# A change to a kernel

A Trainium2 kernel in raw Bass. Each change is traced through the code before it is run; then its result is given, and at the end why.

## The inputs

The reference program's inputs, by name, type and shape:

~~~text
x: float32 [128, 64, 128]
ctx_1024: float32 [128, 64, 128]
mask_BxSxS2_ik1: int32 [128, 64, 64]
L0_attn_Wqkv_w: float32 [384, 128]
L0_attn_Wqkv_b: float32 [384]
L0_attn_out_w: float32 [128, 128]
L0_attn_out_b: float32 [128]
L0_attn_distance_decay: float32 [1]
L0_xattn_Wq: float32 [128, 128]
L0_xattn_bq: float32 [128]
L0_xattn_Wk: float32 [32, 128]
L0_xattn_bk: float32 [32]
L0_xattn_Wv: float32 [32, 128]
L0_xattn_bv: float32 [32]
L0_xattn_Wo: float32 [128, 128]
L0_xattn_bo: float32 [128]
L0_xattn_ln_g: float32 [128]
L0_xattn_ln_b: float32 [128]
L0_ffn_router_w: float32 [8, 128]
L0_ffn_router_b: float32 [8]
L0_ffn_W: float32 [8, 128, 256]
L0_ffn_V: float32 [8, 128, 256]
L0_ffn_W_out: float32 [8, 256, 128]
L1_attn_Wq: float32 [128, 1024]
L1_attn_Wk: float32 [128, 1024]
L1_attn_Wv: float32 [128, 1024]
L1_attn_Wo: float32 [1024, 128]
L1_attn_bo: float32 [128]
L1_xattn_w_cq: float32 [128]
L1_xattn_b_cq: float32 []
L1_xattn_w_c: float32 [128]
L1_xattn_b_c: float32 []
L1_xattn_w_q: float32 [128]
L1_xattn_b_q: float32 []
L1_xattn_W_l: float32 [128, 512]
L1_xattn_b_l: float32 [128]
L1_ffn_wr: float32 [128, 8]
L1_ffn_br: float32 [8]
L1_ffn_w1: float32 [8, 128, 512]
L1_ffn_b1: float32 [8, 512]
L1_ffn_w2: float32 [8, 512, 128]
L1_ffn_b2: float32 [8, 128]
~~~

## The kernel

This version passes the check below. Parts that the changes do not touch are left out, as marked.

~~~python
from contextlib import ExitStack, contextmanager
import numpy as np
import concourse.bass as bass
from concourse import mybir
F32 = mybir.dt.float32
BF16 = mybir.dt.bfloat16
I32 = mybir.dt.int32
U32 = mybir.dt.uint32
ALU = mybir.AluOpType
ACT = mybir.ActivationFunctionType
AX = mybir.AxisListType
P = 128
# ... lines 13 to 20 left out
CAP = 256
# ... lines 22 to 51 left out
def late(t, n):
    return not isinstance(t, int) or t >= n
# ... lines 54 to 189 left out
def small_head_attentions(nc, k):
# ... lines 191 to 195 left out
    with ExitStack() as c:
        def sb(n, shape, dt=F32):
            return c.enter_context(nc.sbuf_tensor(f"sa_{n}", shape, dt))
        def ps(n, shape):
            return c.enter_context(nc.psum_tensor(f"sa_{n}", shape, F32))
# ... lines 201 to 229 left out
        ps_y = ps("ps_y", [P, 512])
# ... lines 231 to 233 left out
        ot_ps, y_ps, xt_ps = (ps_y[:, n * P:(n + 1) * P] for n in range(3))
# ... lines 235 to 299 left out
        def _(pool):
# ... lines 301 to 338 left out
            def step(i, u, cross):
                for stage, behind in ((split_heads, 3), (add_bias, 8), (subtract_max, 4)):
                    n = i - behind
                    if has(n, ITEMS):
                        over = is_cross(n, cross)
                        stage(n, n - NT if over else n, (u - behind) % SLOTS, over)
# ... lines 345 to 348 left out
        def _(pe):
            pe.wait_ge(setup, 2)
            def x_transpose(n, t, v, cross):
# ... lines 352 to 356 left out
                pe.transpose(xt_ps, xn[:, v % 2], k.ident[:]).then_inc(xt_made, 1)
# ... lines 358 to 403 left out
            def p_transpose(n, t, v, cross):
# ... lines 405 to 408 left out
                for m in range(PAIRS):
                    if m % 4 == 0 and has(n + 2, ITEMS):
                        pe.wait_ge(bank_taken, 2 * (n + 2) + 1 + m // 4)
                    mm = pe.transpose(pt_ps[:, m], flat[:, m], k.ident[:])
# ... lines 413 to 424 left out
            def o_transpose(n, t, v, cross):
# ... lines 426 to 430 left out
                pe.transpose(ot_ps, o_sb[:, v % 2].rearrange("p h d -> p (h d)"), k.ident[:]).then_inc(ot_made, 1)
# ... lines 432 to 437 left out
            def step(i, u, cross):
                for stage, behind in ((scores, 4), (project, 2), (o_transpose, 9), (x_transpose, 1), (p_transpose, 6),
                                      (out_project, 9), (project_v, 2), (values, 7)):
                    n = i - behind
                    if has(n, ITEMS):
                        over = is_cross(n, cross)
                        stage(n, n - NT if over else n, (u - behind) % SLOTS, over)
            items(pe, step, 8)
        @block.scalar
        def _(act):
# ... lines 448 to 486 left out
            def step(i, u, cross):
                for stage, behind in ((k_copy, 2), (o_copy, 9), (x_copy, 1), (normalise, 0), (p_copy, 6), (v_copy, 2),
                                      (exponential, 5)):
                    n = i - behind
                    if has(n, ITEMS):
                        over = is_cross(n, cross)
                        stage(n, n - NT if over else n, (u - behind) % SLOTS, over)
# ... lines 494 to 501 left out
        def _(dve):
# ... lines 503 to 573 left out
            def step(i, u, cross):
                for stage, behind in ((weigh, 4), (invert, 8), (q_copy, 2), (divide, 8), (maximum, 4), (residual, 9),
                                      (aggregate, 10), (sums, 9)):
                    n = i - behind
                    if has(n, ITEMS):
                        over = is_cross(n, cross)
                        stage(n, n - NT if over else n, (u - behind) % SLOTS, over)
# ... lines 581 to 586 left out
def project_and_score(nc, k):
    NT = k.tiles
    NG = NT // GROUP
    with ExitStack() as c:
        def sb(n, shape, dt=F32):
            return c.enter_context(nc.sbuf_tensor(f"xp_{n}", shape, dt))
        def banks(n):
            return [c.enter_context(nc.psum_tensor(f"xp_{n}{u}", [P, GROUP, P], F32)) for u in range(2)]
# ... lines 595 to 600 left out
        ps_t, ps_y, ps_x, ps_l = banks("t"), banks("y"), banks("x"), banks("l")
# ... lines 602 to 623 left out
        def _(pe):
            def o_transpose(g):
                if g >= 2:
                    pe.wait_ge(ot_ready, g - 1)
                for n in range(GROUP):
                    mm = pe.transpose(ps_t[g % 2][:, n], k.o_all[:, g * GROUP + n], k.ident[:])
                mm.then_inc(ot_made, 1)
            def project(g):
# ... lines 632 to 634 left out
                for n in range(GROUP):
                    mm = pe.matmul(ps_y[g % 2][:, n], ot[:, g % 2, n], k.x_wo_centred[:], start=True, stop=True)
                mm.then_inc(y_made, 1)
            def x_transpose(g):
# ... lines 639 to 641 left out
                for n in range(GROUP):
                    mm = pe.transpose(ps_x[g % 2][:, n], k.x_res[:, g * GROUP + n], k.ident[:])
# ... lines 644 to 662 left out
        def _(act):
# ... lines 664 to 668 left out
            def x_copy(g):
# ... lines 670 to 672 left out
                act.copy(xt[:, g % 2], ps_x[g % 2][:]).then_inc(xt_ready, 1)
# ... lines 674 to 684 left out
        def _(dve):
            def residual(g):
# ... lines 687 to 690 left out
                for n in range(GROUP):
                    t = g * GROUP + n
                    op = dve.scalar_tensor_tensor(out=k.x_res[:, t], in0=ps_y[g % 2][:, n], scalar=k.o_scale[:, t:t + 1],
# ... lines 694 to 752 left out
def chosen_slots(nc, k, name, top, slots, xn_dram=None):
    NT = k.tiles
    NS = slots
    with ExitStack() as c:
        def sb(n, shape, dt=F32):
            return c.enter_context(nc.sbuf_tensor(f"{name}_{n}", shape, dt))
# ... lines 759 to 796 left out
        ps_l = c.enter_context(nc.psum_tensor(f"{name}_l", [P, 512], F32))
# ... lines 798 to 955 left out
def two_expert_ffn(nc, k):
    NT = k.tiles
    with ExitStack() as c:
        def sb(n, shape, dt=F32):
            return c.enter_context(nc.sbuf_tensor(f"m0_{n}", shape, dt))
# ... lines 961 to 970 left out
        ps_t = c.enter_context(nc.psum_tensor("m0_t", [P, 512], F32))
        ps_h = [c.enter_context(nc.psum_tensor(f"m0_h{n}", [P, 2, 2, CAP], F32)) for n in range(2)]
        ps_y = c.enter_context(nc.psum_tensor("m0_y", [P, 512], F32))
# ... lines 974 to 976 left out
        hid_ready, y_made, y_ready = sem("hid_ready"), sem("y_made"), sem("y_ready")
# ... lines 978 to 1001 left out
        def _(pe):
            def transposes(e):
                if e:
                    pe.wait_ge(xt_ready, e)
                for half in range(HALVES):
                    pe.wait_ge(gathered[HALVES * e + half], 16)
                    mm = pe.transpose(ps_t[:, half * P:(half + 1) * P], xg[:, HALVES * e + half], k.ident[:])
                mm.then_inc(xt_made, 1)
            def hidden(e):
                pe.wait_ge(xt_ready, e + 1)
                if e >= 2:
                    pe.wait_ge(hid_ready, e - 1)
                for n, weight in ((1, k.f0_v), (0, k.f0_w)):
                    for f in range(2):
                        mm = pe.matmul(ps_h[e % 2][:, n, f], weight[:, e, f * P:(f + 1) * P], xgt[:, e % 2],
                                       start=True, stop=True)
                mm.then_inc(h_made, 1)
            def output(e):
                pe.wait_ge(hid_ready, e + 1)
                if e:
                    pe.wait_ge(y_ready, e)
                for half in range(HALVES):
                    for f in range(2):
                        mm = pe.matmul(ps_y[:, half * P:(half + 1) * P], hid[:, e % 2, f, half * P:(half + 1) * P],
# ... lines 1026 to 1035 left out
        def _(act):
            for i in range(NE + 2):
# ... lines 1038 to 1042 left out
                if 1 <= i <= NE:
                    e = i - 1
                    act.wait_ge(h_made, e + 1)
                    if e >= 2:
                        act.wait_ge(hid_ready, e - 1)
                    act.activation(gate[:, e % 2], ps_h[e % 2][:, 1], ACT.Silu).then_inc(gate_ready, 1)
                if i >= 2:
                    e = i - 2
                    act.wait_ge(y_made, e + 1)
                    act.copy(y[:, HALVES * e:HALVES * (e + 1)].rearrange("p n c -> p (n c)"), ps_y[:, 0:CAP])\
# ... lines 1053 to 1061 left out
        def _(dve):
            for e in range(NE):
# ... lines 1064 to 1066 left out
                dve.tensor_tensor(hid[:, e % 2], ps_h[e % 2][:, 0], gate[:, e % 2], ALU.mult).then_inc(hid_ready, 1)
# ... lines 1068 to 1088 left out
def wide_head_attention(nc, k):
# ... lines 1090 to 1093 left out
    with ExitStack() as c:
        def sb(n, shape, dt=F32):
            return c.enter_context(nc.sbuf_tensor(f"wa_{n}", shape, dt))
        def ps(n, shape):
            return c.enter_context(nc.psum_tensor(f"wa_{n}", shape, F32))
# ... lines 1099 to 1178 left out
        def _(pool):
# ... lines 1180 to 1207 left out
            def step(i, u):
                for stage, behind in ((rotate(1), 2), (divide, 4), (add_bias, 5), (rotate(0), 1), (subtract_max, 3),
# ... lines 1210 to 1213 left out
                    if has(i - behind, NT):
                        stage(i - behind, (u - behind) % 2)
# ... lines 1216 to 1222 left out
        def _(pe):
            def x_transpose(i, t, v):
# ... lines 1225 to 1227 left out
                pe.transpose(ps_o[:, 1, 0], xn[:, v % 2], k.ident[:]).then_inc(xt_made, 1)
# ... lines 1229 to 1266 left out
            def p_transpose(i, t, v):
# ... lines 1268 to 1271 left out
                for m in range(PAIRS):
                    mm = pe.transpose(pt_ps[:, m], flat[:, m], k.ident[:])
# ... lines 1274 to 1296 left out
            def step(i, u):
                for stage, behind in ((project(0), 1), (out_project, 5), (x_transpose, 0), (scores, 3), (project(1), 1),
                                      (p_transpose, 4), (project_v, 2), (values, 4)):
                    if has(i - behind, NT):
                        stage(i, i - behind, (u - behind) % 4)
            pipeline(pe, NT, step, LAST, 4, 8)
        @block.scalar
        def _(act):
# ... lines 1305 to 1341 left out
            def step(i, u):
# ... lines 1343 to 1350 left out
                for stage, behind in ((o_copy, 5), (v_copy, 3), (normalise, 0), (x_copy, 0), (p_copy, 4), (exponential, 3)):
# ... lines 1352 to 1358 left out
                    if has(i - behind, NT):
                        stage(i - behind, (u - behind) % 4)
            pipeline(act, NT, step, LAST, 4, 40)
        @block.vector
        def _(dve):
# ... lines 1364 to 1415 left out
            def step(i, u):
                def when(stage, behind):
                    if has(i - behind, NT):
                        stage(i - behind, (u - behind) % 2)
# ... lines 1420 to 1448 left out
def context_scores(nc, k):
    NT = k.tiles
    NG = NT // GROUP
    with ExitStack() as c:
        def sb(n, shape, dt=F32):
            return c.enter_context(nc.sbuf_tensor(f"cs_{n}", shape, dt))
        def banks(n):
            return [c.enter_context(nc.psum_tensor(f"cs_{n}{u}", [P, 512], F32)) for u in range(2)]
# ... lines 1457 to 1466 left out
        ps_x, ps_s, ps_a = banks("x"), banks("s"), banks("a")
# ... lines 1468 to 1503 left out
        def _(pe):
            def x_transpose(g):
# ... lines 1506 to 1508 left out
                for n in range(GROUP):
                    xn_of = k.xn_first[:, g, n] if g < k.first_groups else xn[:, g % 2, n]
                    mm = pe.transpose(ps_x[g % 2][:, n * P:(n + 1) * P], xn_of, k.ident[:])
# ... lines 1512 to 1522 left out
            def att_transpose(g):
# ... lines 1524 to 1526 left out
                for pair in range(GROUP // 2):
                    mm = pe.transpose(ps_a[g % 2][:, pair * P:(pair + 1) * P],
                                      att[:, g % 2, 2 * pair:2 * pair + 2].rearrange("p n s -> p (n s)"), k.ident[:])
# ... lines 1530 to 1547 left out
        def _(act):
# ... lines 1549 to 1560 left out
            def x_copy(g):
                act.wait_ge(xt_made, g + 1)
                act.copy(k.xt_all[:, rows(g)].rearrange("p n c -> p (n c)"), ps_x[g % 2][:]).then_inc(xt_ready, 1)
# ... lines 1564 to 1622 left out
def context_mix(nc, k):
    NT = k.tiles
    NG = NT // GROUP
    with ExitStack() as c:
        def sb(n, shape, dt=F32):
            return c.enter_context(nc.sbuf_tensor(f"cm_{n}", shape, dt))
        def pair_of_banks(n):
            return c.enter_context(nc.psum_tensor(f"cm_{n}", [P, 2, 512], F32))
# ... lines 1631 to 1717 left out
        def _(pe):
            def row_weights_in():
                pe.transpose(ps_w[0:NT, 0:P], k.row_max[:], k.ident[:]).then_inc(m_made, 1)
            def row_weights_out():
                pe.wait_ge(w_ready, 1)
                pe.transpose(ps_w[:, P:P + NT], tw[:].rearrange("n b s -> n (b s)"), k.ident[0:NT, 0:NT]).then_inc(w_made, 1)
# ... lines 1724 to 1819 left out
                   .then_inc(x_added, 1)
                if g >= 2:
                    dve.wait_ge(scores_kept, g - 1)
                dve.tensor_tensor(by_pair(x_scores[:, g % 2]), z_ps[g % 2][:, :, :, P + NE:P + 2 * NE],
                                  k.ln_std[:, rows(g)].rearrange("p (h n) -> p h n", n=2).unsqueeze(3)
                                  .to_broadcast([P, 2, 2, NE]), ALU.mult).then_inc(x_scored, 1)
            def sums(g):
                dve.wait_ge(x_scored, g + 1)
                dve.tensor_tensor(by_pair(k.logits[:, rows(g)]), z_ps[g % 2][:, :, :, P:P + NE], by_pair(x_scores[:, g % 2]),
                                  ALU.add).then_inc(scores_kept, 1)
                dve.wait_ge(x_added, g + 1)
                for n in range(GROUP):
                    op = dve.bn_stats(halves[:, g * GROUP + n], k.x_res[:, g * GROUP + n])
                op.then_inc(summed, 1)
            row_weights()
            for i in range(NG + 2):
                if i >= 2:
                    residual(i - 2)
                    sums(i - 2)
                if k.first_groups <= i + 1 < NG:
                    add_up(i + 1)
                if i < NG:
                    by_mean(i)
            dve.wait_ge(scores_kept, NG)
            dve.tensor_tensor(k.logits[:], k.logits[:], bc(k.bl_scores[:], 1, NT), ALU.add).then_inc(bl_added, 1)
            dve.wait_ge(summed, NG)
            scales_from_halves(dve, k, halves[:], k.mean_var, k.ln_scale[:], k.ln_shift[:], from_halves, newton)
            dve.wait_ge(bl_added, 1)
            finish_scores(dve, k, k.f1_rb, scored)
def one_expert_ffn(nc, k, out_rows):
    NT = k.tiles
    NS = NT + NE - 1
    FF = 4
    DEEP = 8
    AHEAD = 5
    with ExitStack() as c:
        def sb(n, shape, dt=F32):
            return c.enter_context(nc.sbuf_tensor(f"m1_{n}", shape, dt))
        new_sem = c.enter_context(stage_semaphores(nc))
        def sem(n):
            return new_sem(f"m1_{n}")
        WIDTH = k.l1_ffn.shape[2]
        xg = sb("xg", [P, DEEP, 2 * P])
        wt = sb("wt", [P, 4, WIDTH])
        xt = sb("xt", [P, 4, P])
        hid = sb("hid", [P, 4, FF, P])
        xb = sb("xb", [P, 4, P])
        y = sb("y", [P, DEEP, P])
        w1, b1 = wt[:, :, 0:FF * P], wt[:, :, FF * P:FF * P + FF]
        w2 = wt[:, :, FF * P + FF:2 * FF * P + FF].rearrange("p b (f c) -> p b f c", c=P)
        b2 = wt[:, :, 2 * FF * P + FF:WIDTH]
        ps_x = [c.enter_context(nc.psum_tensor(f"m1_x{n}", [P, 512], F32)) for n in range(2)]
        ps_h = [c.enter_context(nc.psum_tensor(f"m1_h{n}", [P, FF, P], F32)) for n in range(4)]
        ps_y = [c.enter_context(nc.psum_tensor(f"m1_y{n}", [P, 512], F32)) for n in range(2)]
        gathered, scattered = k.gathered1, k.scattered1
        wt_ready, xt_made, xt_ready = (sem(n) for n in ("wt_ready", "xt_made", "xt_ready"))
        h_made, hid_ready, y_made, xb_ready, y_ready = (sem(n) for n in ("h_made", "hid_ready", "y_made", "xb_ready",
                                                                          "y_ready"))
        nc.scalar.preload_act_table(ACT.Gelu)
        block = c.enter_context(nc.Block())
        @block.gpsimd
        def _(pool):
            def gather(t):
                if t >= DEEP:
                    pool.wait_ge(xt_made, t - DEEP + 1)
                    pool.wait_ge(xb_ready, t - DEEP + 1)
                pool.indirect_dma_start(xg[:, t % DEEP], None, k.xx_rows,
                                        bass.IndirectOffsetOnAxis(ap=k.gather_idx[:, t:t + 1], axis=0))\
                    .then_inc(gathered[t % DEEP], 16)
            def scatter(t):
                pool.wait_ge(y_ready, t + 1)
                pool.indirect_dma_start(out_rows, bass.IndirectOffsetOnAxis(ap=k.scatter_idx[:, t:t + 1], axis=0),
                                        y[:, t % DEEP], None, bounds_check=NT * P - 1, oob_is_err=False)\
                    .then_inc(scattered[t % DEEP], 16)
            for i in range(NS + AHEAD + 3):
                if i < NS:
                    gather(i)
                if i >= AHEAD + 3:
                    scatter(i - AHEAD - 3)
            for n in range(DEEP):
# ... lines 1900 to 1922 stand in the diff
            def step(i, u):
                for stage, behind in ((transpose, 0), (hidden, 2), (output, 4)):
                    if has(i - behind, NS):
                        stage(i - behind, (u - behind) % DEEP)
            pipeline(pe, NS, step, 4, DEEP)
        @block.scalar
        def _(act):
            def x_copy(t, v):
                act.wait_ge(xt_made, t + 1)
                if late(t, 4):
                    act.wait_ge(h_made, t - 3)
                act.copy(xt[:, v % 4], ps_x[v % 2][:, 0:P]).then_inc(xt_ready, 1)
            def gelu(t, v):
                act.wait_ge(h_made, t + 1)
                if late(t, 4):
                    act.wait_ge(y_made, t - 3)
                for f in range(FF):
                    op = act.activation(hid[:, v % 4, f], ps_h[v % 4][:, f], ACT.Gelu, bias=b1[:, v % 4, f:f + 1])
                op.then_inc(hid_ready, 1)
            def step(i, u):
                for stage, behind in ((x_copy, 0), (gelu, 2)):
                    if has(i - behind, NS):
                        stage(i - behind, (u - behind) % DEEP)
            pipeline(act, NS, step, 2, DEEP)
        @block.vector
        def _(dve):
            def expert_of(t):
                return dve.value_load(k.tile_expert[0:1, t:t + 1], min_val=0, max_val=NE - 1)
            def copy_weights(t, expert):
                if t >= 4:
                    dve.wait_ge(hid_ready, t - 3)
                    dve.wait_ge(y_made, t - 3)
                    dve.wait_ge(xb_ready, t - 3)
                dve.tensor_reduce(wt[:, t % 4], k.l1_ffn[:, expert].unsqueeze(2), AX.X, ALU.max).then_inc(wt_ready, 1)
            def add_bias(t):
                dve.wait_ge(wt_ready, t + 1)
                dve.wait_ge(gathered[t % DEEP], 16 * (t // DEEP + 1))
                if t >= 4:
                    dve.wait_ge(y_ready, t - 3)
                dve.tensor_tensor(xb[:, t % 4], xg[:, t % DEEP, 0:P], b2[:, t % 4], ALU.add).then_inc(xb_ready, 1)
            def add_up(t):
                dve.wait_ge(xb_ready, t + 1)
                if t >= DEEP:
                    dve.wait_ge(scattered[t % DEEP], 16 * (t // DEEP))
                dve.wait_ge(y_made, t + 1)
                dve.tensor_tensor(y[:, t % DEEP], ps_y[t % 2][:, 0:P], xb[:, t % 4], ALU.add).then_inc(y_ready, 1)
            expert = expert_of(0)
            for i in range(NS + 4):
                if i < NS:
                    copy_weights(i, expert)
                if i + 1 < NS:
                    expert = expert_of(i + 1)
                if i >= 4:
                    add_up(i - 4)
                if i < NS:
                    add_bias(i)
def issue_loads(queue, loads, loaded):
    for tile, src in loads:
        queue.dma_start(tile, src).then_inc(loaded, 16)
def build(nc, a):
    NT = a["x"].shape[0]
    k = Kept(NT)
    with ExitStack() as outer:
        new_sem = outer.enter_context(stage_semaphores(nc))
        k.gathered0 = [new_sem(f"gathered0_{n}") for n in range(NE * CAP // P)]
        k.added0 = [new_sem(f"added0_{e}") for e in range(NE)]
        k.gathered1 = [new_sem(f"gathered1_{n}") for n in range(8)]
        k.scattered1 = [new_sem(f"scattered1_{n}") for n in range(8)]
        k.x_loaded = [new_sem(f"x_loaded{g}") for g in range(NT // GROUP)]
        k.ffn_loaded = new_sem("ffn_loaded")
        def res(n, shape, dt=F32, src=None, stack=outer, loads=None):
            t = stack.enter_context(nc.sbuf_tensor(n, shape, dt))
            if src is not None:
                loads.append((t[:], src))
            return t
        def rows(n):
            return a[n].to_broadcast([P, a[n].shape[1]])
        k.in_x, k.in_mask, k.in_ctx_t, k.in_dist, k.in_dd = a["x"], a["mask"], a["ctx_t"], a["dist"], a["dd"]
        k.in_ctx, k.xx_dram = a["ctx"], a["xx_dram"]
        k.xx_rows = k.xx_dram.rearrange("n p c -> (n p) c")
        k.choice_dram, k.xn_dram, k.w_dram = a["choice_dram"], a["xn_dram"], a["w_dram"]
        k.in_index, k.in_tile_number = a["index"], a["tile_number"]
        k.xn_rows = k.xn_dram.rearrange("n p c -> (n p) c")
        k.first_loads = []
        k.later_loads = []
        def first(n, shape, dt=F32, src=None):
            return res(n, shape, dt, src, outer, k.first_loads)
# ... lines 2010 to 2018 left out
        k.ident = first("ident", [P, P], src=a["ident"])
# ... lines 2020 to 2028 left out
        k.before = later("before", [P, P], BF16, src=a["before"])
# ... lines 2030 to 2103 left out
        FF = a["f1_w1"].shape[2]
# ... lines 2105 to 2123 left out
def _layout(v):
# ... lines 2125 to 2130 left out
    o["ident"] = np.eye(P, dtype=f)
# ... lines 2132 to 2212 left out
~~~

## The check

Each version is built for the chip and then run in the instruction-level simulator with its race detector on. The run must end, and the outputs must be finite and agree with the reference within bounds. A version can fail by a data race, a semaphore race, a deadlock, NaN or inf, wrong values, a read of memory that it has not written, or a refusal by the build. The simulator fills memory that was never written with NaN and refuses most reads of bytes that still belong to an earlier tile.

## Change 1, to the kernel above

~~~diff
--- before.py
+++ after.py
@@ -1900,23 +1900,27 @@
                 pool.wait_ge(scattered[n], 16 * len(range(n, NS, DEEP)))
         @block.tensor
         def _(pe):
+            def keep_on(room):
+                pe.matmul(room, k.ident[:], k.ident[:], start=True, stop=True)
             def transpose(t, v):
                 pe.wait_ge(gathered[v], 16 + 2 * (t - v))
                 if late(t, 2):
                     pe.wait_ge(xt_ready, t - 1)
                 pe.transpose(ps_x[v % 2][:, 0:P], xg[:, v, P:2 * P], k.ident[:]).then_inc(xt_made, 1)
             def hidden(t, v):
+                if late(t, 4):
+                    pe.wait_ge(hid_ready, t - 3)
+                keep_on(ps_h[v % 4][:, 0])
                 pe.wait_ge(xt_ready, t + 1)
                 pe.wait_ge(wt_ready, t + 1)
-                if late(t, 4):
-                    pe.wait_ge(hid_ready, t - 3)
                 for f in range(FF):
                     mm = pe.matmul(ps_h[v % 4][:, f], w1[:, v % 4, f * P:(f + 1) * P], xt[:, v % 4], start=True, stop=True)
                 mm.then_inc(h_made, 1)
             def output(t, v):
-                pe.wait_ge(hid_ready, t + 1)
                 if late(t, 2):
                     pe.wait_ge(y_ready, t - 1)
+                keep_on(ps_y[v % 2][:, 0:P])
+                pe.wait_ge(hid_ready, t + 1)
                 for f in range(FF):
                     mm = pe.matmul(ps_y[v % 2][:, 0:P], hid[:, v % 4, f], w2[:, v % 4, f], start=(f == 0), stop=(f == FF - 1))
                 mm.then_inc(y_made, 1)
~~~

### Trace

1. The diff, hunk by hunk.
- New helper `keep_on(room)`: one matmul of `k.ident[:]` by `k.ident[:]` into `room`, `start=True, stop=True`, no increment.
- `hidden`: the `hid_ready` wait (t - 3, from t = 4) moves to the front. `keep_on(ps_h[v % 4][:, 0])` follows it, then the `xt_ready` and `wt_ready` waits.
- `output`: the `y_ready` wait (t - 1, from t = 2) moves to the front. `keep_on(ps_y[v % 2][:, 0:P])` follows it, then `hid_ready` at t + 1.

2. Operand legality. `k.ident = first("ident", [P, P], ...)` has the default dtype F32, so both inputs are fp32 SBUF tiles of 128 by 128. `ps_h[n]` is `[P, FF, P]` F32, so `[:, 0]` is 128 columns. `ps_y[n][:, 0:P]` is also 128 columns. Each output is 512 bytes per partition inside one 2 KiB bank, fp32, from TensorE. The `_layout` function fills ident with `np.eye`, so the values are finite. The transposes earlier in this block already read `k.ident`, so no new reader comes before its load.

3. Is `ps_h[v % 4]` free when the dummy lands? Its last reader is `gelu(t - 4)`, whose fourth activation raises `hid_ready` to t - 3. ScalarE is strict FIFO, so the earlier three reads come before it.
- t = 0..3: four distinct banks, no previous reader in this phase.
- t = 4, v = 4: bank 0, wait `hid_ready` >= 1, so gelu(0) is finished.
- t = 9, v = 1: bank 1, wait 6, so gelu(5) is finished; 5 % 4 = 1.
- t = NS - 1: wait NS - 4, so gelu(NS - 5) is finished, same bank because DEEP = 8 is a multiple of 4.
The wait precedes `keep_on`, which closes the bank conflict too. Gelus t - 3 to t - 1 read the other three banks.

4. Is `ps_y[v % 2]` free? The reader is `add_up(t - 2)` on VectorE, which raises `y_ready` to t - 1. At t = 2 the wait is 1 and add_up(0) is done; at t = 9 it is 8 and add_up(7) is done; at the last trip it is NS - 2, after add_up(NS - 3). add_up(t - 1) may still run, but in the other bank. The moved wait sits above the dummy.

5. Could a consumer take the identity product for a result? `gelu(t)` waits for `h_made` >= t + 1 and `add_up(t)` for `y_made` >= t + 1. Both increments stay on the last real matmul, and the dummy has none, so the counts are unchanged.

6. Does the dummy leak into sums? In the Trainium skill's PSUM page a matmul with the first flag clears the written bits of its bank and quadrants and overwrites. In `hidden` the f = 0 matmul has `start=True` over the same 128 columns. In `output` f = 0 has `start=(f == 0)`, true, and f = 1..3 accumulate on it. MATMULs start and complete in program order, so the dummy lands first.

7. Does clearing a bank's bits break an open group? The preceding `output(t - 2)` in that bank ended with f = 3 and was read before the wait passed. `hidden(t - 4)` is likewise complete. `keep_on` never falls between the matmuls of a group; transposes use `ps_x`.

8. Early trips: hidden(0) runs at i = 2, after transpose(2), which waited for `xt_ready` >= 1. Formerly `wt_ready` >= 1, from VectorE, also stood before the first write to `ps_h[0]`. Could VectorE still read that bank from the preceding phase? The transposes of i = 0 already write PSUM before any VectorE wait here, and they depend on gathers. The phase opens a new `nc.Block()`; the ends of the earlier phases are left out. Output(0) at i = 4 comes after hidden(0), hence after `wt_ready` >= 1.

9. Deadlock or semaphore race? Each real matmul group needs the same set of waits as before, only in another order, and nothing is incremented between them. In `output`, `y_ready` >= t - 1 needs add_up(t - 2), which needs `y_made` >= t - 1 from output(t - 2), already issued. In `hidden`, `hid_ready` >= t - 3 needs gelu(t - 4), fed by hidden(t - 4). No cycle appears, and every threshold is unchanged.

10. Weighing. The operands are legal, results are overwritten, and counts are kept. The riskiest access is the dummy into `ps_y[v % 2]` before `hid_ready`; `pe.wait_ge(y_ready, t - 1)` above it closes it. A small doubt remains over the first use of `ps_h[0]` across the phase boundary. The forecast is a pass.

Verdict before the run: it passes the check (chance of passing: 94 in 100).

### Result

The version passed the check. It also gave the right result on a Trainium2 chip.

## Why change 1 passed

A near version failed with a data race:

~~~text
PsumBankConflict: PSUM bank conflict (core 0): Activation READ(m1_x0) and the earlier PE WRITE(m1_x0) both use PSUM bank 0, partitions 0-31, and nothing orders them: the earlier instruction is PE instruction #12879 and engine Activation is only synchronized with PE instructions through #12874.
Prior Instruction I-20710 :  PE Matmult out=[dt.float32@m1_x0_set+128:[[512, 128], [1, 128]]] in=[dt.float32@ident_set:[[128, 128], [1, 128]], dt.float32@ident_set:[[128, 128], [1, 128]]] start_tensor_calc=True stop_tensor_calc=True tile_size=(128, 128) tile_position=(0, 0) 
[cut]
~~~

From that version to this one:

~~~diff
--- before.py
+++ after.py
@@ -1901,4 +1901,6 @@
         @block.tensor
         def _(pe):
+            def keep_on(room):
+                pe.matmul(room, k.ident[:], k.ident[:], start=True, stop=True)
             def transpose(t, v):
                 pe.wait_ge(gathered[v], 16 + 2 * (t - v))
@@ -1907,26 +1909,24 @@
                 pe.transpose(ps_x[v % 2][:, 0:P], xg[:, v, P:2 * P], k.ident[:]).then_inc(xt_made, 1)
             def hidden(t, v):
+                if late(t, 4):
+                    pe.wait_ge(hid_ready, t - 3)
+                keep_on(ps_h[v % 4][:, 0])
                 pe.wait_ge(xt_ready, t + 1)
                 pe.wait_ge(wt_ready, t + 1)
-                if late(t, 4):
-                    pe.wait_ge(hid_ready, t - 3)
                 for f in range(FF):
                     mm = pe.matmul(ps_h[v % 4][:, f], w1[:, v % 4, f * P:(f + 1) * P], xt[:, v % 4], start=True, stop=True)
                 mm.then_inc(h_made, 1)
             def output(t, v):
-                pe.wait_ge(hid_ready, t + 1)
                 if late(t, 2):
                     pe.wait_ge(y_ready, t - 1)
+                keep_on(ps_y[v % 2][:, 0:P])
+                pe.wait_ge(hid_ready, t + 1)
                 for f in range(FF):
                     mm = pe.matmul(ps_y[v % 2][:, 0:P], hid[:, v % 4, f], w2[:, v % 4, f], start=(f == 0), stop=(f == FF - 1))
                 mm.then_inc(y_made, 1)
-            def keep_on(room):
-                pe.matmul(room, k.ident[:], k.ident[:], start=True, stop=True)
             def step(i, u):
                 for stage, behind in ((transpose, 0), (hidden, 2), (output, 4)):
                     if has(i - behind, NS):
                         stage(i - behind, (u - behind) % DEEP)
-                        if behind:
-                            keep_on(ps_x[u % 2][:, behind * 64:behind * 64 + P])
             pipeline(pe, NS, step, 4, DEEP)
         @block.scalar
~~~

The easiest place to break is the new `keep_on` write into a bank that another engine may still be reading. In `hidden`, `pe.wait_ge(hid_ready, t - 3)` stands before `keep_on(ps_h[v % 4][:, 0])`, so `gelu(t - 4)`, the bank's last reader, has finished. In `output`, `pe.wait_ge(y_ready, t - 1)` stands before `keep_on(ps_y[v % 2][:, 0:P])`, so `add_up(t - 2)` has finished. The next readers wait for `h_made` or `y_made`, raised only after the real matmuls, and their `start=True` overwrites the identity product.

The near version wrote `ps_x[u % 2]` after `hidden` and `output`. At `behind` 2 the columns are 128 to 255, the `m1_x0_set+128` of the message. `transpose(i)` had already raised `xt_made`, so `x_copy(i)` could read columns 0 to 127 of that bank while the dummy wrote. The numbers fit: likely #12874 is the transpose that `x_copy` waits for, the four `hidden` matmuls follow, and #12879 is the dummy.

The deciding rule is in the message and in the Trainium skill's PSUM page: two engines must be ordered per bank and 32-partition quadrant, even on disjoint columns. This version has no dummy in `ps_x`, and its dummies sit behind the waits of their own banks.

The trace in hindsight. The forecast was right. Steps 3 and 4 decided it: they recount the `hid_ready` and `y_ready` thresholds and find each dummy behind the wait for its bank's last reader. Steps 5 and 6 close the reader's side and the overwrite. Step 8 rested on left-out lines for the boundary with the earlier phase. The passing run reports no conflict there in the simulator, and the chip run gave the right result; neither run shows those lines.

To carry over. When a filler matmul is added, check that TensorE has already waited for the last reader of the whole target bank, and that no increment has yet released the next reader. Unused columns of a bank that another engine is reading are not a free place.
